# A change to a kernel

A Trainium2 kernel in raw Bass. Each change is traced through the code before it is run; then its result is given, and at the end why.

## The inputs

From the reference program:

~~~python
kernel_name = 'mk_early_fusion_d1_tok_img1024_r4_52950c'
~~~

The reference program's inputs, by name, type and shape:

~~~text
x: float32 [128, 3, 64, 64]
txt: float32 [128, 32, 256]
L0_tok_W: float32 [256, 768]
L0_tok_b: float32 [256]
L0_tok_pos_emb: float32 [16, 256]
L0_attn_W_qkv: float32 [256, 768]
L0_attn_b_qkv: float32 [768]
L0_attn_W_out: float32 [256, 256]
L0_attn_b_out: float32 [256]
L0_ffn_weight: float32 [256, 256]
L0_ffn_ln_gamma: float32 [256]
L0_ffn_ln_beta: float32 [256]
~~~

## The kernel

This version passes the check below.

~~~python
from contextlib import ExitStack
import concourse.bass as bass
from concourse import mybir
F32 = mybir.dt.float32
F16 = mybir.dt.float16
ALU = mybir.AluOpType
ACT = mybir.ActivationFunctionType
AX = mybir.AxisListType
P = 128
ST = 16
R = 3
J = 16
D = 16
S = R * J
SP2 = 64
E = 256
QKV = 3 * E
KT = E // P
KX = 768 // P
UNITS = 8
SLOTS = 8
SCALE = float(2 * E) ** -0.5
MASKED = -3.0e38
LN_EPS = 1e-5
FFN_LN_EPS = 1e-3
QB = 128.0
BOUND = float(E)
F16_TOP = 2.0 ** 15
TINY = 1e-30
CLIP = QB - 1e-5
def build(nc, x_patches, txt_whole, txt_part, tok_w, tok_b, pos, w_qkv, b_qkv, w_out, b_out, w_ffn,
          ln_gamma, ln_beta, out):
    with ExitStack() as ctx:
        def sb(name, shape, dt=F32):
            return ctx.enter_context(nc.sbuf_tensor(name, shape, dt))
        def sem(name):
            return ctx.enter_context(nc.semaphore(name))
        H = sb("H", [P, ST, R * E])
        XNT = sb("XNT", [P, ST, KT * R * P])
        wq_sb = sb("wq_sb", [P, KT, QKV])
        wo_sb = sb("wo_sb", [P, KT, E])
        wf_sb = sb("wf_sb", [P, KT, E])
        tw_sb = sb("tw_sb", [P, KX, E])
        bq_sb = sb("bq_sb", [P, QKV])
        bo_sb = sb("bo_sb", [P, E])
        posb = sb("posb", [P, E])
        gam = sb("gam", [P, KT])
        bet = sb("bet", [P, KT])
        mask = sb("mask", [P, S])
        ident = sb("ident", [P, P])
        half = sb("half", [P, R])
        pmax = sb("pmax", [P, ST])
        small = sb("small", [P, 32])
        xp = [sb(f"xp{i}", [P, KX, P]) for i in range(2)]
        emb = [sb(f"emb{i}", [P, E]) for i in range(2)]
        st1 = sb("st1", [P, R, 6])
        mv1 = sb("mv1", [P, R, 2])
        ve1 = sb("ve1", [P, R])
        rs1 = sb("rs1", [P, R])
        z1 = sb("z1", [P, R, E])
        hT = sb("hT", [P, KT, R * P])
        qkv = sb("qkv", [P, R, QKV])
        qp = sb("qp", [P, J, 32])
        kp = sb("kp", [P, J, 32])
        qT = [sb(f"qT{i}", [P, 32 * S]) for i in range(2)]
        kT = [sb(f"kT{i}", [P, 32 * S]) for i in range(2)]
        vT = [sb(f"vT{i}", [P, 64, D + 1]) for i in range(2)]
        Sm = [sb(f"Sm{i}", [P, SLOTS, S]) for i in range(2)]
        mx = [sb(f"mx{i}", [P, SLOTS]) for i in range(2)]
        Pr = [sb(f"Pr{i}", [P, SLOTS, SP2]) for i in range(2)]
        PT = [sb(f"PT{i}", [P, 4, P]) for i in range(2)]
        OT = sb("OT", [P, 32, S])
        O = sb("O", [P, S, 32])
        rc = sb("rc", [P, S])
        sa = sb("sa", [P, R, E])
        st2 = sb("st2", [P, R, 6])
        mv2 = sb("mv2", [P, R, 2])
        ve2 = sb("ve2", [P, R])
        rs2 = sb("rs2", [P, R])
        z2 = sb("z2", [P, R, E])
        saT = z2[:].rearrange("p r e -> p (r e)").rearrange("p (k m) -> p k m", k=KT)
        zero = z2[:, 0, 0:P]
        def halves(t):
            h = t[:].bitcast(F16)
            return h.rearrange("p (c w) -> p c w", w=2) if len(h.shape) == 2 else h.rearrange("p j (c w) -> p j c w", w=2)
        qp16, kp16 = halves(qp), halves(kp)
        qT16, kT16 = [halves(t) for t in qT], [halves(t) for t in kT]
        unscale = small[:, 22:23]
        psS = [ctx.enter_context(nc.psum_tensor(f"psS{i}", [P, SLOTS, SP2], F32)) for i in range(2)]
        psO = [ctx.enter_context(nc.psum_tensor(f"psO{i}", [P, 512], F32)) for i in range(2)]
        psP = ctx.enter_context(nc.psum_tensor("psP", [P, 4, P], F32))
        psA = [ctx.enter_context(nc.psum_tensor(f"psA{i}", [P, 512], F32)) for i in range(2)]
        psC = ctx.enter_context(nc.psum_tensor("psC", [P, 512], F32))
        w_tok, w_pos, w_q, w_o, w_ffn_in = sem("w_tok"), sem("w_pos"), sem("w_q"), sem("w_o"), sem("w_ffn_in")
        wq_max, wq_all, wq_sc = sem("wq_max"), sem("wq_all"), sem("wq_sc")
        s_pos, s_abs = sem("s_pos"), sem("s_abs")
        s_zero, s_one, s_const, s_prep, s_pool0 = sem("s_zero"), sem("s_one"), sem("s_const"), sem("s_prep"), sem("s_pool0")
        ld_x = [sem(f"ld_x{i}") for i in range(2)]
        ld_t = [sem(f"ld_t{i}") for i in range(2)]
        ld_e = [sem(f"ld_e{i}") for i in range(2)]
        e_mm, e_ev = sem("e_mm"), sem("e_ev")
        bn1, av1, pw1, r1, zz1 = sem("bn1"), sem("av1"), sem("pw1"), sem("r1"), sem("zz1")
        h_mm, h_ev = sem("h_mm"), sem("h_ev")
        q_mm, q_ev, qk_hi, qk_lo, qk_t = sem("q_mm"), sem("q_ev"), sem("qk_hi"), sem("qk_lo"), sem("qk_t")
        v_mm, v_ev = sem("v_mm"), sem("v_ev")
        s_mm, s_ev, s_max, s_sub, s_exp = sem("s_mm"), sem("s_ev"), sem("s_max"), sem("s_sub"), sem("s_exp")
        p_mm, p_ev, o_mm, o_ev = sem("p_mm"), sem("p_ev"), sem("o_mm"), sem("o_ev")
        o_t, o_rc, o_sa = sem("o_t"), sem("o_rc"), sem("o_sa")
        c_mm, c_ev, w_mm, w_ev, h_bias = sem("c_mm"), sem("c_ev"), sem("w_mm"), sem("w_ev"), sem("h_bias")
        bn2, av2, pw2, r2, zz2 = sem("bn2"), sem("av2"), sem("pw2"), sem("r2"), sem("zz2")
        t_mm, t_ev, a_max = sem("t_mm"), sem("t_ev"), sem("a_max")
        g_max, g_all, g_sc = sem("g_max"), sem("g_all"), sem("g_sc")
        x_sc, x_cl, y_mm, y_ev = sem("x_sc"), sem("x_cl"), sem("y_mm"), sem("y_ev")
        st_o = [sem(f"st_o{i}") for i in range(2)]
        ONES = 11
        def after(s, per, k):
            return s * per + k
        def alone(eng):
            eng.nop(nofuse=True)
        def A_bank(par, use):
            return psA[(par + use) % 2]
        def A_free(eng, s, use, emb=True):
            if use < 2 or (use == 2 and not emb):
                if not (isinstance(s, int) and s == 0):
                    eng.wait_ge(v_ev, after(s - 1, 4, 3 + use % 2))
            elif use == 2:
                eng.wait_ge(e_ev, after(s + 1, 1, 1))
            elif use < 5:
                eng.wait_ge(h_ev, after(s, 2, use - 2))
            elif use < 11:
                eng.wait_ge(q_ev, after(s, 6, use - 4))
            else:
                eng.wait_ge(v_ev, after(s, 4, use - 10))
        def unit(s, par, n, prev, cur):
            if n >= 0:
                return (s, par, n) if cur else None
            return (s - 1, 1 - par, n + UNITS) if prev else None
        def half_count(s, n):
            return s * 2 + n // 4
        def pe_iteration(pe, s, par, prev, cur, nxt, emb):
            for t in range(8):
                if cur:
                    pe_scores(pe, s, par, t, 0, prev)
                pe_stages(pe, s, par, prev, nxt, emb, t, 0)
                if cur:
                    pe_scores(pe, s, par, t, 1, prev)
                pe_stages(pe, s, par, prev, nxt, emb, t, 1)
                if u := unit(s, par, t - 2, prev, cur):
                    pe_values(pe, *u)
                pe_stages(pe, s, par, prev, nxt, emb, t, 2)
                if u := unit(s, par, t - 1, prev, cur):
                    pe_turn(pe, *u)
                pe_stages(pe, s, par, prev, nxt, emb, t, 3)
        def pe_scores(pe, s, par, t, part, prev):
            c, hh = t % 4, t // 4
            if part == 0:
                if t == 0:
                    pe.wait_ge(qk_t, after(s, 6, 6))
                if t >= 2 or prev:
                    pe.wait_ge(s_ev, after(s, 8, t - 1))
                alone(pe)
            for slot in range(4 * part, 4 * part + 4):
                for v in range(2):
                    g = 16 * hh + 2 * slot + v
                    for low in range(2):
                        mm = nc.tensor.matmul(psS[t % 2][64 * v:64 * v + S, slot, 0:S],
                                              qT16[par][32 * c:32 * c + 32, g * S:(g + 1) * S, 1],
                                              kT16[par][32 * c:32 * c + 32, g * S:(g + 1) * S, 1 - low],
                                              start=(low == 0), stop=(low == 1))
            if part == 1:
                mm.then_inc(s_mm, 1)
        def pe_turn(pe, us, up, un):
            pe.wait_ge(s_exp, after(us, 8, un + 1))
            if un > 0 or not (isinstance(us, int) and us == 0):
                pe.wait_ge(p_ev, after(us, 8, un))
            for k in range(4):
                mm = nc.tensor.transpose(psP[:, k, :], Pr[un % 2][:, 2 * k:2 * k + 2, :].rearrange("p a b -> p (a b)"),
                                         ident[:])
            mm.then_inc(p_mm, 1)
        def pe_values(pe, us, up, un):
            c, hh = un % 4, un // 4
            pe.wait_ge(p_ev, after(us, 8, un + 1))
            if un == 0:
                pe.wait_ge(v_ev, after(us, 4, 4))
            if c == 0 and not (isinstance(us, int) and us == 0 and hh == 0):
                pe.wait_ge(o_ev, half_count(us, un))
            alone(pe)
            for hu in range(2):
                for kk in range(4):
                    for v in range(2):
                        g = c * 16 + (4 * hh + kk) * 2 + v
                        mm = nc.tensor.matmul(psO[hu][32 * c:32 * c + D + 1, (2 * kk + v) * S:(2 * kk + v + 1) * S],
                                              vT[up][64 * hu:64 * hu + S, g, :],
                                              PT[un % 2][64 * hu:64 * hu + S, kk, 64 * v:64 * v + S],
                                              start=True, stop=True)
            mm.then_inc(o_mm, 1)
        EMBED = [(0, 1), (0, 3)]
        NORM = (1, 1)
        PROJECT = [(1, 3), (2, 1), (2, 2), (3, 0), (4, 1), (5, 1)]
        VALUES = [(6, 1), (7, 0)]
        OUTPUTS = [(2, 3), (3, 1)]
        PROJECT_OUT = [(3, 3), (4, 2), (5, 0)]
        NORM2 = [(6, 3), (7, 1)]
        def pe_stages(pe, s, par, prev, nxt, emb, t, part):
            at = (t, part)
            n, p = s + 1, 1 - par
            if emb and at in EMBED:
                pe_embed(pe, s + 2, par, EMBED.index(at))
            if nxt and at == NORM:
                pe_norm(pe, n, p, emb)
            if prev and at in OUTPUTS:
                pe_turn_outputs(pe, s - 1, OUTPUTS.index(at))
            if nxt and at in PROJECT:
                pe_project(pe, n, p, PROJECT.index(at) // 2, PROJECT.index(at) % 2)
            if nxt and at in VALUES:
                pe_turn_values(pe, n, p, VALUES.index(at))
            if prev and at in PROJECT_OUT:
                pe_project_out(pe, s - 1, PROJECT_OUT.index(at))
            if prev and at in NORM2:
                pe_turn_norm(pe, s - 1, NORM2.index(at))
        def pe_embed(pe, s, par, part):
            if part == 0:
                pe.wait_ge(ld_x[par], (s - par) * 8 + 16)
                if not (isinstance(s, int) and s == 0):
                    A_free(pe, s - 1, 0)
            for k in range(part * KX // 2, (part + 1) * KX // 2):
                mm = nc.tensor.matmul(A_bank(1 - par, 0)[:, 0:E], xp[par][:, k, :], tw_sb[:, k, :],
                                      start=(k == 0), stop=(k == KX - 1))
            if part == 1:
                mm.then_inc(e_mm, 1)
        def pe_norm(pe, s, par, emb):
            pe.wait_ge(zz1, after(s, 3, 3))
            for k in range(KT):
                A_free(pe, s, 1 + k, emb)
                for r in range(R):
                    mm = nc.tensor.transpose(A_bank(par, 1 + k)[:, r * P:(r + 1) * P], z1[:, r, k * P:(k + 1) * P],
                                             ident[:])
                mm.then_inc(h_mm, 1)
        def pe_project(pe, s, par, r, ch):
            if (r, ch) == (0, 0):
                pe.wait_ge(h_ev, after(s, 2, 2))
            A_free(pe, s, 3 + 2 * r + ch)
            for k in range(KT):
                mm = nc.tensor.matmul(A_bank(par, 3 + 2 * r + ch)[:, 0:384], hT[:, k, r * P:(r + 1) * P],
                                      wq_sb[:, k, ch * 384:(ch + 1) * 384], start=(k == 0), stop=(k == KT - 1))
            mm.then_inc(q_mm, 1)
        def pe_turn_values(pe, s, par, part):
            if part == 0:
                pe.wait_ge(q_ev, after(s, 6, 6))
            rows = qkv[:].rearrange("p r (j c) -> p (r j) c", c=S)
            for q in range(2 * part, 2 * part + 2):
                A_free(pe, s, 9 + q)
                alone(pe)
                for i in range(4):
                    mm = nc.tensor.transpose(A_bank(par, 9 + q)[0:S, i * P:(i + 1) * P], rows[:, :, 2 * D + 4 * q + i],
                                             ident[:])
                mm.then_inc(v_mm, 1)
        def pe_turn_outputs(pe, s, k):
            if k > 0:
                pe.wait_ge(c_ev, after(s, 2, 1))
            else:
                pe.wait_ge(o_sa, after(s, 1, 1))
                if not (isinstance(s, int) and s == 0):
                    pe.wait_ge(t_ev, after(s - 1, 2, 2))
            for r in range(R):
                mm = nc.tensor.transpose(psC[:, r * P:(r + 1) * P], sa[:, r, k * P:(k + 1) * P], ident[:])
            mm.then_inc(c_mm, 1)
        def pe_project_out(pe, s, r):
            pe.wait_ge(*((c_ev, after(s, 2, 2)) if r == 0 else (w_ev, after(s, 3, r))))
            for k in range(KT):
                mm = nc.tensor.matmul(psC[:, 0:E], saT[:, k, r * P:(r + 1) * P], wo_sb[:, k, :],
                                      start=(k == 0), stop=(k == KT - 1))
            mm.then_inc(w_mm, 1)
        def pe_turn_norm(pe, s, k):
            if k == 0:
                pe.wait_ge(zz2, after(s, 3, 3))
                pe.wait_ge(w_ev, after(s, 3, 3))
            else:
                pe.wait_ge(t_ev, after(s, 2, 1))
            for r in range(R):
                mm = nc.tensor.transpose(psC[:, r * P:(r + 1) * P], z2[:, r, k * P:(k + 1) * P], ident[:])
            mm.then_inc(t_mm, 1)
        def act_iteration(act, s, par, prev, cur, nxt, emb):
            n, p = s + 1, 1 - par
            for t in range(8):
                if nxt and t == 1:
                    act_norm1(act, n, p)
                if (u := unit(s, par, t - 2, prev, cur)) and u[2] % 4 == 3:
                    act_half(act, *u)
                if prev and t == 3:
                    act_outputs(act, s - 1, 1)
                if prev and t == 7:
                    act_norm2(act, s - 1, 0)
                if nxt and t == 7:
                    act_values(act, n, p, 1)
                if prev and t == 7:
                    act_norm2(act, s - 1, 1)
                if u := unit(s, par, t - 1, prev, cur):
                    us, up, un = u
                    act.wait_ge(p_mm, after(us, 8, un + 1))
                    if un >= 2 or not (isinstance(us, int) and us == 0):
                        act.wait_ge(o_mm, after(us, 8, un - 1))
                    nc.scalar.activation(PT[un % 2][:], psP[:], ACT.Copy).then_inc(p_ev, 1)
                if cur:
                    act.wait_ge(s_sub, after(s, 8, t + 1))
                    nc.scalar.activation(Pr[t % 2][:, :, 0:S], Pr[t % 2][:, :, 0:S], ACT.Exp).then_inc(s_exp, 1)
                if prev and t == 2:
                    act_outputs(act, s - 1, 0)
                if nxt and t in (2, 4, 5):
                    act_high(act, n, (2, 4, 5).index(t))
                if nxt and t == 6:
                    act_values(act, n, p, 0)
        def act_high(act, s, r):
            act.wait_ge(q_ev, after(s, 6, 2 * r + 2))
            if r > 0 or not (isinstance(s, int) and s == 0):
                act.wait_ge(qk_t, after(s, 6, 2 * r))
            rows = qkv[:, r, :].rearrange("p (j c) -> p j c", c=S)
            nc.scalar.activation(qp16[:, :, 0:D, 1], rows[:, :, 0:D], ACT.Copy).then_inc(qk_hi, 1)
            nc.scalar.activation(kp16[:, :, :, 1].rearrange("p j (u d) -> p j u d", u=2),
                                 rows[:, :, D:2 * D].unsqueeze(2).to_broadcast([P, J, 2, D]), ACT.Copy).then_inc(qk_hi, 1)
        def act_norm1(act, s, par):
            if not (isinstance(s, int) and s == 0):
                act.wait_ge(q_mm, after(s - 1, 6, 6))
            for k in range(KT):
                act.wait_ge(h_mm, after(s, 2, k + 1))
                nc.scalar.activation(hT[:, k, :], A_bank(par, 1 + k)[:, 0:R * P], ACT.Copy).then_inc(h_ev, 1)
        def act_values(act, s, par, part):
            if part == 0 and not (isinstance(s, int) and s < 2):
                act.wait_ge(o_mm, after(s - 2, 8, 8))
            for q in range(2 * part, 2 * part + 2):
                act.wait_ge(v_mm, after(s, 4, q + 1))
                src = A_bank(par, 9 + q)[0:S, :].rearrange("p (e g u v) -> p u g v e", e=4, u=2, v=2)
                for hu in range(2):
                    dst = vT[par][64 * hu:64 * hu + S, :, 4 * q:4 * q + 4].rearrange("p (g v) e -> p g v e", v=2)
                    a = nc.scalar.activation(dst, src[:, hu], ACT.Copy)
                a.then_inc(v_ev, 1)
        def act_half(act, us, up, un):
            hh = un // 4
            act.wait_ge(o_mm, after(us, 8, un + 1))
            if hh == 0 and not (isinstance(us, int) and us == 0):
                act.wait_ge(o_t, after(us - 1, 1, 1))
            for hu in range(2):
                dst = OT[:, 16 * hh:16 * hh + 16, :].rearrange("p (k u v) s -> p u k v s", u=2, v=2)[:, hu]
                src = psO[hu][:, 0:8 * S].rearrange("p (k v s) -> p k v s", k=4, v=2)
                a = nc.scalar.activation(dst, src, ACT.Copy)
            a.then_inc(o_ev, 1)
        def act_outputs(act, s, k):
            if k == 0 and not (isinstance(s, int) and s == 0):
                act.wait_ge(t_mm, after(s - 1, 2, 2))
            act.wait_ge(c_mm, after(s, 2, k + 1))
            nc.scalar.activation(saT[:, k, :], psC[:, 0:R * P], ACT.Copy).then_inc(c_ev, 1)
        def act_norm2(act, s, k):
            act.wait_ge(t_mm, after(s, 2, k + 1))
            dst = XNT[:, bass.ds(s, 1), k * R * P:(k + 1) * R * P]
            nc.scalar.activation(dst, psC[:, 0:R * P].unsqueeze(1), ACT.Identity, bias=bet[:, k:k + 1],
                                 scale=gam[:, k:k + 1]).then_inc(t_ev, 1)
        def pool_iteration(pool, s, par, prev, cur, nxt, emb):
            for t in range(8):
                if cur:
                    pool.wait_ge(s_max, after(s, 8, t + 1))
                    if t >= 2 or prev:
                        pool.wait_ge(p_mm, after(s, 8, t - 1))
                    nc.gpsimd.tensor_tensor(Pr[t % 2][:, :, 0:S], Sm[t % 2][:],
                                            mx[t % 2][:].unsqueeze(2).to_broadcast([P, SLOTS, S]),
                                            ALU.subtract).then_inc(s_sub, 1)
                if emb and t == 7:
                    power1(pool, s + 2)
                if nxt and t == 2:
                    pool.wait_ge(zz1, after(s + 1, 3, 3))
                    h = H[:, bass.ds(s + 1, 1), :].rearrange("p a (r e) -> p (a r) e", r=R)
                    nc.gpsimd.tensor_tensor(h, h, bo_sb[:].unsqueeze(1).to_broadcast([P, R, E]),
                                            ALU.add).then_inc(h_bias, 1)
                if prev and t == 5:
                    power(pool, s - 1, av2, mv2, ve2, 1.0 + FFN_LN_EPS, FFN_LN_EPS * LN_EPS, pw2, zz2, rs2, r2)
                if nxt and t in (3, 4, 6):
                    pool_low(pool, s + 1, (3, 4, 6).index(t))
        def pool_low(pool, s, r):
            rows = qkv[:, r, :].rearrange("p (j c) -> p j c", c=S)
            pool.wait_ge(qk_hi, after(s, 6, 2 * r + 2))
            nc.gpsimd.tensor_tensor(qp16[:, :, D:2 * D, 1], rows[:, :, 0:D], qp16[:, :, 0:D, 1],
                                    ALU.subtract).then_inc(qk_lo, 1)
            nc.gpsimd.tensor_tensor(kp16[:, :, :, 0].rearrange("p j (u d) -> p j u d", u=2),
                                    rows[:, :, D:2 * D].unsqueeze(2).to_broadcast([P, J, 2, D]),
                                    kp16[:, :, :, 1].rearrange("p j (u d) -> p j u d", u=2),
                                    ALU.subtract).then_inc(qk_lo, 1)
        def power1(pool, s):
            power(pool, s, av1, mv1, ve1, 1.0, LN_EPS, pw1, zz1, rs1, r1)
        def power(pool, s, av, mv, ve, a, b, done, used, rs, ready):
            pool.wait_ge(av, after(s, 3, 3))
            alone(pool)
            nc.gpsimd.tensor_scalar(ve[:], mv[:, :, 1], a, b, ALU.mult, ALU.add).then_inc(done, 1)
            pool.wait_ge(done, after(s, 1, 1))
            if not (isinstance(s, int) and s == 0):
                pool.wait_ge(used, after(s - 1, 3, 3))
            nc.gpsimd.tensor_tensor(rs[:], ve[:], half[:], ALU.pow).then_inc(ready, 1)
        def dve_iteration(dve, s, par, prev, cur, nxt, emb):
            n, p = s + 1, 1 - par
            for t in range(8):
                if cur:
                    dve.wait_ge(s_mm, after(s, 8, t + 1))
                    if t >= 2 or prev:
                        dve.wait_ge(s_sub, after(s, 8, t - 1))
                    nc.vector.scalar_tensor_tensor(Sm[t % 2][:], psS[t % 2][:, :, 0:S], unscale,
                                                   mask[:].unsqueeze(1).to_broadcast([P, SLOTS, S]),
                                                   ALU.mult, ALU.add).then_inc(s_ev, 1)
                    dve.wait_ge(s_ev, after(s, 8, t + 1))
                    nc.vector.tensor_reduce(mx[t % 2][:], Sm[t % 2][:], AX.X, ALU.max).then_inc(s_max, 1)
                if nxt and t == 0:
                    dve.wait_ge(r1, after(n, 1, 1))
                    if not (isinstance(s, int) and s == -1):
                        dve.wait_ge(h_mm, after(s, 2, 2))
                    for r in range(R):
                        nc.vector.tensor_scalar(z1[:, r, :].unsqueeze(1), H[:, bass.ds(n, 1), r * E:(r + 1) * E], mv1[:, r, 0:1],
                                                rs1[:, r:r + 1], ALU.subtract, ALU.mult).then_inc(zz1, 1)
                if emb and t == 0:
                    dve_embed(dve, s + 2, par)
                if prev and t == 1:
                    dve.wait_ge(o_ev, after(s - 1, 2, 2))
                    nc.vector.transpose(O[:], OT[:].rearrange("p g s -> p s g")).then_inc(o_t, 1)
                    dve.wait_ge(o_t, after(s - 1, 1, 1))
                    nc.vector.reciprocal(rc[:], O[:, :, D]).then_inc(o_rc, 1)
                if nxt and t == 2:
                    dve_project(dve, n, p, 0, 0)
                if prev and t == 2:
                    dve.wait_ge(o_rc, after(s - 1, 1, 1))
                    if not (isinstance(s, int) and s == 1):
                        dve.wait_ge(c_mm, after(s - 2, 2, 2))
                    nc.vector.tensor_tensor(sa[:].rearrange("p r (j e) -> p (r j) e", e=D), O[:, :, 0:D],
                                            rc[:].unsqueeze(2).to_broadcast([P, S, D]), ALU.mult).then_inc(o_sa, 1)
                if nxt and t == 2:
                    dve_project(dve, n, p, 0, 1)
                if nxt and t == 3:
                    dve_project(dve, n, p, 1, 0)
                    dve_project(dve, n, p, 1, 1)
                if prev and t == 4:
                    dve_residual(dve, s - 1, 0)
                if nxt and t == 4:
                    dve_turn(dve, n, p, 0)
                if nxt and t == 4:
                    dve_project(dve, n, p, 2, 0)
                if prev and t == 4:
                    dve_residual(dve, s - 1, 1)
                if prev and t == 5:
                    dve_residual(dve, s - 1, 2)
                if nxt and t == 5:
                    dve_project(dve, n, p, 2, 1)
                if prev and t == 5:
                    dve.wait_ge(w_ev, after(s - 1, 3, 3))
                    stats(dve, s - 1, st2, mv2, bn2, av2)
                if nxt and t == 5:
                    dve_turn(dve, n, p, 1)
                if prev and t == 6:
                    dve.wait_ge(r2, after(s - 1, 1, 1))
                    if not (isinstance(s, int) and s == 1):
                        dve.wait_ge(t_mm, after(s - 2, 2, 2))
                    for r in range(R):
                        nc.vector.tensor_scalar(z2[:, r, :].unsqueeze(1), H[:, bass.ds(s - 1, 1), r * E:(r + 1) * E],
                                                mv2[:, r, 0:1], rs2[:, r:r + 1], ALU.subtract, ALU.mult).then_inc(zz2, 1)
                if nxt and t == 7:
                    dve_turn(dve, n, p, 2)
                if emb and t == 7:
                    stats1(dve, s + 2, par)
                if prev and t == 7:
                    dve.wait_ge(t_ev, after(s - 1, 2, 2))
                    nc.vector.tensor_reduce(pmax[:, bass.ds(s - 1, 1)], XNT[:, bass.ds(s - 1, 1), :], AX.X, ALU.max,
                                            apply_absolute_value=True).then_inc(a_max, 1)
        def stats1(dve, s, par):
            dve.wait_ge(ld_e[par], (s - par) * 24 + 48)
            dve.wait_ge(ld_t[par], (s - par) * 16 + 32)
            stats(dve, s, st1, mv1, bn1, av1)
        def dve_embed(dve, s, par):
            dve.wait_ge(e_mm, after(s, 1, 1))
            if not (isinstance(s, int) and s < 2):
                dve.wait_ge(ld_e[par], (s - par) * 24)
            nc.vector.tensor_tensor(emb[par][:], A_bank(1 - par, 0)[:, 0:E], posb[:], ALU.add).then_inc(e_ev, 1)
        def dve_residual(dve, s, r):
            dve.wait_ge(w_mm, after(s, 3, r + 1))
            if r == 0:
                dve.wait_ge(h_bias, after(s, 1, 1))
            h = H[:, bass.ds(s, 1), r * E:(r + 1) * E]
            nc.vector.tensor_tensor(h, h, psC[:, 0:E].unsqueeze(1), ALU.add).then_inc(w_ev, 1)
        def dve_project(dve, s, par, r, ch):
            if (r, ch) == (0, 0) and not (isinstance(s, int) and s == 0):
                dve.wait_ge(v_mm, after(s - 1, 4, 4))
                dve.wait_ge(qk_lo, after(s - 1, 6, 6))
            dve.wait_ge(q_mm, after(s, 6, 2 * r + ch + 1))
            nc.vector.tensor_tensor(qkv[:, r, ch * 384:(ch + 1) * 384], A_bank(par, 3 + 2 * r + ch)[:, 0:384],
                                    bq_sb[:, ch * 384:(ch + 1) * 384], ALU.add).then_inc(q_ev, 1)
        def dve_turn(dve, s, par, r):
            if r == 0 and not (isinstance(s, int) and s < 2):
                dve.wait_ge(s_mm, after(s - 2, 8, 8))
            dve.wait_ge(qk_lo, after(s, 6, 2 * r + 2))
            for dst, src in ((qT[par], qp), (kT[par], kp)):
                view = dst[:].rearrange("p (g s) -> p s g", s=S)[:, r * J:(r + 1) * J, :]
                nc.vector.transpose(view, src[:]).then_inc(qk_t, 1)
        def stats(dve, s, st, mv, bn, av):
            alone(dve)
            for r in range(R):
                nc.vector.bn_stats(st[:, r, :], H[:, bass.ds(s, 1), r * E:(r + 1) * E]).then_inc(bn, 1)
            dve.wait_ge(bn, after(s, 3, 3))
            alone(dve)
            for r in range(R):
                nc.vector.bn_aggr(mv[:, r, :], st[:, r, :]).then_inc(av, 1)
        def load_x(sp, s, par):
            if not (isinstance(s, int) and s < 2):
                sp.wait_ge(e_mm, after(s - 2, 1, 1))
            sp.dma_start(xp[par][:].rearrange("p k m -> p (k m)").unsqueeze(1),
                         x_patches[bass.ds(s, 1)].rearrange("s p f -> p s f")).then_inc(ld_x[par], 16)
        def load_t(sp, s, par):
            if not (isinstance(s, int) and s < 2):
                sp.wait_ge(ld_t[par], (s - par) * 16)
            sp.dma_start(H[48:P, bass.ds(s, 1), :], txt_whole[bass.ds(s, 1)].rearrange("s p f -> p s f")).then_inc(ld_t[par], 16)
            sp.dma_start(H[40:48, bass.ds(s, 1), E:3 * E], txt_part[bass.ds(s, 1)].rearrange("s p f -> p s f")).then_inc(ld_t[par], 16)
        def place_e(sp, s, par):
            sp.wait_ge(e_ev, after(s, 1, 1))
            for r, (a, b) in enumerate(((0, 48), (48, 88), (88, 128))):
                sp.dma_start(H[0:b - a, bass.ds(s, 1), r * E:(r + 1) * E], emb[par][a:b, :].unsqueeze(1)).then_inc(ld_e[par], 16)
        def sp_iteration(sp, s, par, prev, cur, nxt, emb):
            if emb:
                if not (isinstance(s, int) and s + 3 >= ST):
                    load_x(sp, s + 3, 1 - par)
                load_t(sp, s + 2, par)
                place_e(sp, s + 2, par)
        def iterations(eng, iteration, after_first=None):
            iteration(eng, -1, 1, False, False, True, True)
            if after_first:
                after_first()
            iteration(eng, 0, 0, False, True, True, True)
            with eng.Fori(0, (ST - 4) // 2) as i:
                iteration(eng, i * 2 + 1, 1, True, True, True, True)
                iteration(eng, i * 2 + 2, 0, True, True, True, True)
            iteration(eng, ST - 3, 1, True, True, True, True)
            iteration(eng, ST - 2, 0, True, True, True, False)
            iteration(eng, ST - 1, 1, True, True, False, False)
            iteration(eng, ST, 0, True, False, False, False)
        xq = [xp[i][:].rearrange("p k m -> p (k m)")[:, 0:KT * R * P] for i in range(2)]
        ybanks = [psS[0], psS[1], psP, psA[0], psA[1], psC]
        ybank = [b[:].rearrange("p a b -> p (a b)") if len(b[:].shape) == 3 else b[:] for b in ybanks]
        def quantised(eng, one):
            for b in range(2):
                one(b, b)
            with eng.Fori(1, ST // 2) as i:
                for b in range(2):
                    one(i * 2 + b, b)
        with nc.Block() as block:
            @block.gpsimd
            def _(pool):
                nc.gpsimd.memset(zero, 0.0).then_inc(s_zero, 1)
                nc.gpsimd.memset(mask[:], 0.0).then_inc(s_zero, 1)
                pool.wait_ge(s_zero, 2)
                nc.gpsimd.affine_select(out=ident[:], in_=zero, compare_op=ALU.not_equal, fill=1.0, base=0,
                                        pattern=[[-1, P]], channel_multiplier=1).then_inc(s_const, 1)
                for v in range(2):
                    pool.wait_ge(s_const, v + 1)
                    m = mask[64 * v:64 * v + 64, :]
                    nc.gpsimd.affine_select(out=m, in_=m, compare_op=ALU.is_ge, fill=MASKED, base=0,
                                            pattern=[[-1, S]], channel_multiplier=1).then_inc(s_const, 1)
                def mean():
                    pool.wait_ge(s_abs, 1)
                    nc.gpsimd.partition_all_reduce(small[:, 1:2], small[:, 0:1], P,
                                                   bass.bass_isa.ReduceOp.add).then_inc(s_pool0, 1)
                pool.wait_ge(s_one, ONES)
                pool.wait_ge(s_const, 3)
                pool.wait_ge(wq_max, 4)
                nc.gpsimd.partition_all_reduce(small[:, 16:18], small[:, 12:14], P,
                                               bass.bass_isa.ReduceOp.max).then_inc(wq_all, 1)
                pool.wait_ge(wq_all, 1)
                pool.wait_ge(w_o, 16 * 2)
                power1(pool, 0)
                iterations(pool, pool_iteration, mean)
                pool.wait_ge(g_max, 1)
                nc.gpsimd.partition_all_reduce(small[:, 6:7], small[:, 5:6], P, bass.bass_isa.ReduceOp.max).then_inc(g_all, 1)
            @block.scalar
            def _(act):
                act.wait_ge(s_one, ONES)
                act.wait_ge(w_ffn_in, 16 * 3)
                iterations(act, act_iteration)
                act.wait_ge(g_sc, 3)
                def act_scale(s, b):
                    if not isinstance(s, int):
                        act.wait_ge(y_mm, s * 3 - 3)
                    nc.scalar.activation(xq[b].unsqueeze(1), XNT[:, bass.ds(s, 1), :], ACT.Identity, bias=small[:, 9:10],
                                         scale=small[:, 10:11]).then_inc(x_sc, 1)
                quantised(act, act_scale)
            @block.vector
            def _(dve):
                for b in range(2):
                    nc.vector.memset(psS[b][:], 0.0).then_inc(s_one, 1)
                    nc.vector.memset(Pr[b][:], 0.0).then_inc(s_one, 1)
                    nc.vector.memset(vT[b][:, :, D:D + 1], 1.0).then_inc(s_one, 1)
                    nc.vector.memset(psO[b][:], 0.0).then_inc(s_one, 1)
                nc.vector.memset(qp[:], 0.0).then_inc(s_one, 1)
                nc.vector.memset(half[:], -0.5).then_inc(s_one, 1)
                nc.vector.memset(small[:, 9:10], 0.0).then_inc(s_one, 1)
                dve.wait_ge(w_pos, 16 * 4)
                nc.vector.tensor_tensor(posb[:], posb[:], emb[1][:], ALU.add).then_inc(s_pos, 1)
                dve.wait_ge(s_pos, 1)
                dve_embed(dve, 0, 0)
                dve.wait_ge(w_q, 16 * 2)
                wq_parts = wq_sb[:].rearrange("p k (j g d) -> p (k j) g d", g=3, d=D)[:, :, 0:2, :]
                bq_parts = bq_sb[:].rearrange("p (j g d) -> p j g d", g=3, d=D)[:, :, 0:2, :]
                for i, (parts, largest) in enumerate(((wq_parts, small[:, 12:14]), (bq_parts, small[:, 14:16]))):
                    rows = O[:].rearrange("p s g -> p (s g)")[:, 0:parts.shape[1] * 2].rearrange("p (a g) -> p a g", g=2)
                    nc.vector.tensor_reduce(rows, parts, AX.X, ALU.max, apply_absolute_value=True).then_inc(wq_max, 1)
                    dve.wait_ge(wq_max, 2 * i + 1)
                    nc.vector.tensor_reduce(largest, rows.rearrange("p a g -> p g a"), AX.X, ALU.max).then_inc(wq_max, 1)
                    dve.wait_ge(wq_max, 2 * i + 2)
                stats1(dve, 0, 0)
                dve.wait_ge(wq_all, 1)
                nc.vector.scalar_tensor_tensor(small[:, 18:20], small[:, 16:18], BOUND, small[:, 14:16], ALU.mult,
                                               ALU.add).then_inc(wq_sc, 1)
                dve.wait_ge(wq_sc, 1)
                nc.vector.tensor_scalar(small[:, 24:26], small[:, 18:20], 1.0 / F16_TOP, TINY, ALU.mult,
                                        ALU.add).then_inc(wq_sc, 1)
                dve.wait_ge(wq_sc, 2)
                nc.vector.reciprocal(small[:, 20:22], small[:, 24:26]).then_inc(wq_sc, 1)
                nc.vector.scalar_tensor_tensor(unscale, small[:, 24:25], SCALE, small[:, 25:26], ALU.mult,
                                               ALU.mult).then_inc(wq_sc, 1)
                dve.wait_ge(wq_sc, 4)
                for g in range(2):
                    for parts in (wq_parts, bq_parts):
                        nc.vector.tensor_scalar(parts[:, :, g, :], parts[:, :, g, :], small[:, 20 + g:21 + g], None,
                                                ALU.mult).then_inc(wq_sc, 1)
                dve.wait_ge(wq_sc, 8)
                dve.wait_ge(s_const, 3)
                def weight_sum():
                    dve.wait_ge(w_ffn_in, 16 * 3)
                    nc.vector.tensor_reduce(small[:, 0:1], wf_sb[:].rearrange("p k n -> p (k n)"), AX.X, ALU.add,
                                            apply_absolute_value=True).then_inc(s_abs, 1)
                iterations(dve, dve_iteration, weight_sum)
                dve.wait_ge(a_max, ST)
                nc.vector.tensor_reduce(small[:, 5:6], pmax[:], AX.X, ALU.max).then_inc(g_max, 1)
                prep = [0]
                def step(ins):
                    prep[0] += 1
                    ins.then_inc(s_prep, 1)
                    dve.wait_ge(s_prep, prep[0])
                dve.wait_ge(s_pool0, 1)
                dve.wait_ge(q_mm, 6 * ST)
                step(nc.vector.tensor_scalar(small[:, 2:3], small[:, 1:2], 1.0 / (E * E), None, ALU.mult))
                step(nc.vector.tensor_scalar(small[:, 3:4], small[:, 2:3], 1e-5, 0.5, ALU.add, ALU.mult))
                step(nc.vector.tensor_scalar(small[:, 4:5], small[:, 3:4], -1.0, None, ALU.mult))
                flat = wf_sb[:].rearrange("p k n -> p (k n)")
                below = hT[:].rearrange("p k n -> p (k n)")[:, 0:KT * E]
                step(nc.vector.tensor_scalar(below, flat, small[:, 4:5], None, ALU.is_lt))
                step(nc.vector.scalar_tensor_tensor(flat, flat, small[:, 3:4], below, ALU.is_gt, ALU.subtract))
                dve.wait_ge(g_all, 1)
                nc.vector.reciprocal(small[:, 7:8], small[:, 6:7]).then_inc(g_sc, 1)
                nc.vector.tensor_scalar(small[:, 8:9], small[:, 6:7], small[:, 2:3], 1.0 / QB, ALU.mult,
                                        ALU.mult).then_inc(g_sc, 1)
                dve.wait_ge(g_sc, 2)
                nc.vector.tensor_scalar(small[:, 10:11], small[:, 7:8], QB, None, ALU.mult).then_inc(g_sc, 1)
                def dve_clip(s, b):
                    dve.wait_ge(x_sc, s + 1)
                    nc.vector.tensor_scalar(xq[b], xq[b], CLIP, -CLIP, ALU.min, ALU.max).then_inc(x_cl, 1)
                def dve_add(s, b):
                    h = H[:, bass.ds(s, 1), :]
                    for r in range(R):
                        dve.wait_ge(y_mm, s * 3 + r + 1)
                        nc.vector.scalar_tensor_tensor(h[:, :, r * E:(r + 1) * E], ybank[3 * b + r][:, 0:E].unsqueeze(1),
                                                       small[:, 8:9], h[:, :, r * E:(r + 1) * E],
                                                       ALU.mult, ALU.add).then_inc(y_ev, 1)
                dve_clip(0, 0)
                dve_clip(1, 1)
                dve_add(0, 0)
                with dve.Fori(1, ST // 2) as i:
                    dve_clip(i * 2, 0)
                    dve_add(i * 2 - 1, 1)
                    dve_clip(i * 2 + 1, 1)
                    dve_add(i * 2, 0)
                dve_add(ST - 1, 1)
            @block.tensor
            def _(pe):
                pe.wait_ge(w_tok, 16)
                pe_embed(pe, 0, 0, 0)
                pe_embed(pe, 0, 0, 1)
                pe.wait_ge(s_const, 1)
                pe.wait_ge(s_one, ONES)
                pe.wait_ge(wq_sc, 8)
                pe.wait_ge(w_o, 16 * 2)
                iterations(pe, pe_iteration)
                pe.wait_ge(s_ev, 8 * ST)
                pe.wait_ge(p_ev, 8 * ST)
                pe.wait_ge(v_ev, 4 * ST)
                pe.wait_ge(t_ev, 2 * ST)
                def pe_one(s, b):
                    pe.wait_ge(x_cl, s + 1)
                    for r in range(R):
                        if not isinstance(s, int):
                            pe.wait_ge(y_ev, s * 3 - 5 + r)
                        for k in range(KT):
                            mm = nc.tensor.matmul(ybank[3 * b + r][:, 0:E], xq[b][:, (k * R + r) * P:(k * R + r + 1) * P],
                                                  wf_sb[:, k, :], start=(k == 0), stop=(k == KT - 1))
                        mm.then_inc(y_mm, 1)
                quantised(pe, pe_one)
            @block.sync
            def _(sp):
                sp.dma_start(tw_sb[:], tok_w.rearrange("(k p) n -> p k n", p=P)).then_inc(w_tok, 16)
                load_x(sp, 0, 0)
                sp.dma_start(emb[1][:], tok_b.partition_broadcast(P)).then_inc(w_pos, 16)
                for r, (a, b) in enumerate(((0, 48), (48, 88), (88, 128))):
                    rows = pos[r:16:3, :]
                    sp.dma_start(posb[a:b, :], rows.unsqueeze(1).to_broadcast([(b - a) // 8, 8, E])).then_inc(w_pos, 16)
                load_t(sp, 0, 0)
                sp.dma_start(wq_sb[:], w_qkv.rearrange("(k p) n -> p k n", p=P)).then_inc(w_q, 16)
                load_x(sp, 1, 1)
                sp.dma_start(bq_sb[:], b_qkv.partition_broadcast(P)).then_inc(w_q, 16)
                sp.dma_start(wo_sb[:], w_out.rearrange("(k p) n -> p k n", p=P)).then_inc(w_o, 16)
                sp.dma_start(bo_sb[:], b_out.partition_broadcast(P)).then_inc(w_o, 16)
                place_e(sp, 0, 0)
                sp.dma_start(wf_sb[:], w_ffn.rearrange("(k p) n -> p k n", p=P)).then_inc(w_ffn_in, 16)
                with nc.allow_non_contiguous_dma(reason="256 values"):
                    sp.dma_start(gam[:], ln_gamma.rearrange("(k p) -> p k", p=P)).then_inc(w_ffn_in, 16)
                    sp.dma_start(bet[:], ln_beta.rearrange("(k p) -> p k", p=P)).then_inc(w_ffn_in, 16)
                iterations(sp, sp_iteration)
                with sp.Fori(0, ST // 2) as i:
                    for b in range(2):
                        s = i * 2 + b
                        sp.wait_ge(y_ev, s * 3 + 3)
                        sp.dma_start(out[bass.ds(s, 1)].rearrange("s p f -> p s f"),
                                     H[:, bass.ds(s, 1), :]).then_inc(st_o[b], 16)
                for b in range(2):
                    sp.wait_ge(st_o[b], 16 * (ST // 2))
def kernel(x, txt, L0_tok_W, L0_tok_b, L0_tok_pos_emb, L0_attn_W_qkv, L0_attn_b_qkv, L0_attn_W_out, L0_attn_b_out,
           L0_ffn_weight, L0_ffn_ln_gamma, L0_ffn_ln_beta):
    import numpy as np
    import concourse.bacc as bacc
    from concourse.bass_utils import run_bass_kernel_spmd
    p = np.ascontiguousarray(x).reshape(ST, 8, 3, 4, 16, 4, 16).transpose(2, 4, 6, 0, 3, 5, 1)
    p = p.reshape(KX, P, ST, 16, 8)
    order = [n for r in range(R) for n in range(r, 16, R)]
    p = np.ascontiguousarray(p[:, :, :, order].transpose(2, 1, 0, 3, 4)).reshape(ST, P, KX * P)
    t = np.ascontiguousarray(txt).reshape(ST, 8, 32 * E)
    whole = np.ascontiguousarray(t[:, :, 2 * E:].reshape(ST, 8, 10, R * E).transpose(0, 2, 1, 3)).reshape(ST, 80, R * E)
    part = np.ascontiguousarray(t[:, :, 0:2 * E])
    arrays = {
        "x_patches": p, "txt_whole": whole, "txt_part": part, "tok_w": np.ascontiguousarray(np.transpose(L0_tok_W)),
        "tok_b": L0_tok_b, "pos": L0_tok_pos_emb, "w_qkv": L0_attn_W_qkv, "b_qkv": L0_attn_b_qkv,
        "w_out": L0_attn_W_out, "b_out": L0_attn_b_out, "w_ffn": L0_ffn_weight, "ln_gamma": L0_ffn_ln_gamma,
        "ln_beta": L0_ffn_ln_beta,
    }
    arrays = {n: np.ascontiguousarray(a) for n, a in arrays.items()}
    nc = bacc.Bacc("TRN2", target_bir_lowering=False, num_devices=1)
    args = [nc.dram_tensor(n, a.shape, mybir.dt.from_np(a.dtype), kind="ExternalInput").ap() for n, a in arrays.items()]
    args.append(nc.dram_tensor("out", (ST, P, R * E), F32, kind="ExternalOutput").ap())
    build(nc, *args)
    got = run_bass_kernel_spmd(nc, [arrays], core_ids=[0]).results[0]["out"]
    return np.ascontiguousarray(np.reshape(got, (ST, 16, 8, R * E)).transpose(0, 2, 1, 3)).reshape(128, 48, E)
~~~

## The check

Each version is built for the chip and then run in the instruction-level simulator with its race detector on. The run must end, and the outputs must be finite and agree with the reference within bounds. A version can fail by a data race, a semaphore race, a deadlock, NaN or inf, wrong values, a read of memory that it has not written, or a refusal by the build. The simulator fills memory that was never written with NaN and refuses most reads of bytes that still belong to an earlier tile.

## Change 1, to the kernel above

~~~diff
--- before.py
+++ after.py
@@ -139,6 +139,7 @@
             return s * 2 + n // 4
         def pe_iteration(pe, s, par, prev, cur, nxt, emb):
             for t in range(8):
+                pe_stages(pe, s, par, prev, nxt, emb, t, -1)
                 if cur:
                     pe_scores(pe, s, par, t, 0, prev)
                 pe_stages(pe, s, par, prev, nxt, emb, t, 0)
@@ -194,13 +195,13 @@
                                               PT[un % 2][64 * hu:64 * hu + S, kk, 64 * v:64 * v + S],
                                               start=True, stop=True)
             mm.then_inc(o_mm, 1)
-        EMBED = [(0, 1), (0, 3)]
+        EMBED = [(0, -1), (0, 1)]
         NORM = (1, 1)
         PROJECT = [(1, 3), (2, 1), (2, 2), (3, 0), (4, 1), (5, 1)]
-        VALUES = [(6, 1), (7, 0)]
+        VALUES = [(6, 1), (6, 3)]
         OUTPUTS = [(2, 3), (3, 1)]
         PROJECT_OUT = [(3, 3), (4, 2), (5, 0)]
-        NORM2 = [(6, 3), (7, 1)]
+        NORM2 = [(7, 1), (7, 3)]
         def pe_stages(pe, s, par, prev, nxt, emb, t, part):
             at = (t, part)
             n, p = s + 1, 1 - par
@@ -289,27 +290,29 @@
                     act_half(act, *u)
                 if prev and t == 3:
                     act_outputs(act, s - 1, 1)
-                if prev and t == 7:
-                    act_norm2(act, s - 1, 0)
                 if nxt and t == 7:
                     act_values(act, n, p, 1)
                 if prev and t == 7:
-                    act_norm2(act, s - 1, 1)
+                    act_norm2(act, s - 1, 0)
+                if nxt and t == 4:
+                    act_high(act, n, 1)
                 if u := unit(s, par, t - 1, prev, cur):
                     us, up, un = u
                     act.wait_ge(p_mm, after(us, 8, un + 1))
                     if un >= 2 or not (isinstance(us, int) and us == 0):
                         act.wait_ge(o_mm, after(us, 8, un - 1))
                     nc.scalar.activation(PT[un % 2][:], psP[:], ACT.Copy).then_inc(p_ev, 1)
+                if prev and t == 7:
+                    act_norm2(act, s - 1, 1)
                 if cur:
                     act.wait_ge(s_sub, after(s, 8, t + 1))
                     nc.scalar.activation(Pr[t % 2][:, :, 0:S], Pr[t % 2][:, :, 0:S], ACT.Exp).then_inc(s_exp, 1)
                 if prev and t == 2:
                     act_outputs(act, s - 1, 0)
-                if nxt and t in (2, 4, 5):
-                    act_high(act, n, (2, 4, 5).index(t))
-                if nxt and t == 6:
+                if nxt and t == 5:
                     act_values(act, n, p, 0)
+                if nxt and t in (2, 5):
+                    act_high(act, n, t // 2)
         def act_high(act, s, r):
             act.wait_ge(q_ev, after(s, 6, 2 * r + 2))
             if r > 0 or not (isinstance(s, int) and s == 0):
~~~

### Trace

1. The hunks, in order.
- `pe_iteration`: a new call `pe_stages(..., t, -1)` before the first half of the scores of each t. Only an entry with part -1 can act there.
- `EMBED` moves from (0,1),(0,3) to (0,-1),(0,1). It touches psA, xp, `ld_x`, `e_mm` and the `v_ev` wait in `A_free`.
- `VALUES` second part moves from (7,0) to (6,3). It touches psA, qkv, `v_mm` and `v_ev`.
- `NORM2` moves from (6,3),(7,1) to (7,1),(7,3). It touches psC, z2, `t_mm`, `t_ev`, `zz2` and `w_ev`.
- ACT at t=7: `act_values` part 1 now comes first, then `act_norm2` 0, the PT copy, then `act_norm2` 1.
- ACT at t=4: `act_high(act, n, 1)` moves ahead of the PT copy.
- ACT: `act_values` part 0 moves from t=6 to t=5, ahead of the last `act_high`.
- ACT: the old `(2, 4, 5).index(t)` call becomes `act_high(act, n, t // 2)` for t in (2, 5). It touches qp16, kp16, `qk_hi`, `q_ev` and `qk_t`.

2. Embed on PE, first trip s=-1. `pe_embed(pe, 1, 1, 0)` waits `ld_x[1] >= (1-1)*8+16 = 16`, met by `load_x(sp, 1, 1)` in the SP prologue. `A_free(pe, 0, 0)` has use=0 and s=0, so it waits for nothing. The bank is `A_bank(0, 0)` = psA[0]. The prologue embed of step 0 used `A_bank(1, 0)` = psA[1], so its reader `dve_embed(dve, 0, 0)` is on another bank. A middle trip, s=5: `A_free(pe, 6, 0)` waits `v_ev >= 5*4+3... `, to be recomputed from `after(s - 1, 4, 3 + use % 2)` with s=6: 5*4+3 = 23.

3. Count 23 is the third value copy of step 5, made by `act_values` part 1 in iteration 4 at ACT t=7. That copy needs `v_mm` from PE at (6,3) of iteration 4, which is issued before PE reaches iteration 5. ACT places it ahead of the t=7 waits on `t_mm` and `p_mm`. So the earlier embed adds no cycle there. The last embed is in iteration 13 (ST-3) for step 15, and follows the same form.

4. Values at (6,3). `pe_turn_values` part 1 does q=2,3, with `A_free` uses 11 and 12. These wait `v_ev >= 4s+1` and `4s+2`, the copies of part 0. ACT issues part 0 at t=5, after Exp of t=5. It waits `v_mm >= 4n+1`, issued by PE at (6,1). Does PE need something from ACT after that point in order to get to (6,1)? With cur true, PE passes `pe_turn` at t=5 (needs `s_exp` for unit 4, already issued) and scores of t=6 (`s_ev` 5). `pe_turn_values` part 0 waits `q_ev >= 6n+6`. The last of those is `dve_project(2, 1)` at DVE t=5, which follows `dve_turn(0)` at t=4 and precedes `dve_turn(1)`. This chain leans on row block 0 and not on block 2, provided block 0 has been converted. Whether block 0 is converted is the next matter.

5. `act_high`, arithmetic of the new argument. The old mapping was 2→0, 4→1, 5→2. The new one: t=2 gives `2 // 2` = 1, t=4 gives the literal 1, t=5 gives `5 // 2` = 2. The calls are therefore r = 1, 1, 2, and r=0 is never called. Is this harmless, just an altered index, or does a wait depend on it? The function begins:
`act.wait_ge(q_ev, after(s, 6, 2 * r + 2))`
`if r > 0 or not (isinstance(s, int) and s == 0): act.wait_ge(qk_t, after(s, 6, 2 * r))`.

6. First trip, s=-1, n=0, ACT at t=2, r=1. The waits are `q_ev >= 4` and, because r > 0, `qk_t >= 2`. ACT before that point: `act_norm1(act, 0, 0)` at t=1 waits `h_mm` 1 and 2, and has no `q_mm` wait because s is 0. It completes and raises `h_ev` to 2.

7. Does `q_ev` reach 4? PE projects at (1,3), (2,1), (2,2), (3,0) for uses 3 to 6. Uses 3 and 4 need `h_ev` 1 and 2; uses 5 and 6 need `q_ev` 1 and 2. DVE runs `dve_project` (0,0), (0,1) at t=2 and (1,0), (1,1) at t=3, with no extra wait at step 0. So `q_ev` reaches 4 and the first wait is met.

8. Does `qk_t` reach 2? Its only increments are the two transposes in `dve_turn`. The first call is `dve_turn(dve, 0, 0, 0)` at DVE t=4, guarded by `dve.wait_ge(qk_lo, after(s, 6, 2 * r + 2))`, which is `qk_lo >= 2`. `qk_lo` is raised only in `pool_low`. The first call, at Pool t=3, opens with `pool.wait_ge(qk_hi, after(s, 6, 2 * r + 2))`, which is `qk_hi >= 2`. `qk_hi` is raised only by the two activations in `act_high`, after its waits. No earlier `act_high` exists in any prologue: the scalar block waits on `s_one` and `w_ffn_in`, then enters `iterations`. So `qk_hi` is 0.

9. The cycle is closed: ACT waits for `qk_t` 2, held by DVE waiting for `qk_lo` 2, held by Pool waiting for `qk_hi` 2, held by ACT. The Trainium skill's page "GPSIMD Engine Reference" is not needed to break a tie here, since each waiter blocks later work on its own in-order queue and no increment is in flight.

10. The other engines at that moment. DVE stops at t=4 before `dve_project(2, 0)`, so `q_ev` stays at 4. PE issues (4,1) and (5,1), whose `A_free` waits are `q_ev` 3 and 4, then stops in `pe_turn_values` at `q_ev >= 6`. SP in its first iterations loads step 1 and places its embedding, then waits on `e_ev` for step 2, which never comes. Nothing outside the cycle can raise `qk_t`.

11. Could another failure come first? Up to the hang, the reordered work executed is only the embed of step 1. Its bank psA[0] is read by `dve_embed` behind `e_mm` 2, and `pe_norm` takes psA[0] again (use 2) after `e_ev >= 2`. psA[1] (use 1) is guarded by `zz1 >= 3`, which DVE issues after `dve_embed(0)`; `z1` itself needs `r1`, which descends from `stats1`, itself behind the placed embedding of step 0. No unordered pair appears. Build legality: no operand shape or dtype changed, and t // 2 is in range for `qkv[:, r, :]`.

12. NORM2 at (7,1),(7,3) and the t=7 ACT order, briefly. `act_norm2` 0 needs `t_mm` from (7,1) and precedes the PT copy. PE at (7,3) waits `t_ev` of that, after `pe_turn`, and `act_norm2` 1 follows the copy. That order is consistent and is never reached.

13. Weighing: the fault is the index `t // 2` at t=2, which skips row block 0. It is certain on every schedule, occurs in the very first iteration, and no race or uninitialised read precedes it. The hang is met first. The forecast is a deadlock.

Verdict before the run: it deadlocks (chance of passing: 2 in 100).

### Result

The version deadlocked.

~~~text
DeadlockException: Deadlock detected!
simulate(): machine quiescent with 21 timeline(s) still parked — deadlock:
  core 0 I-1242: parked on SemWait { wait: SyncWait { sync_type: semaphore, id: 133, ant_name: Some("qk_lo"), wait_mode: sem_ge_imm, wait_value: Some(2), wait_reg: None }, receive_overhead_ns: 7 }
  core 0 I-2320: parked on SemWait { wait: SyncWait { sync_type: semaphore, id: 131, ant_name: Some("q_ev"), wait_mode: sem_ge_imm, wait_value: Some(6), wait_reg: None }, receive_overhead_ns: 12 }
  core 0 I-478: parked on SemWait { wait: SyncWait { sync_type: semaphore, id: 134, ant_name: Some("qk_t"), wait_mode: sem_ge_imm, wait_value: Some(2), wait_reg: None }, receive_overhead_ns: 8 }
[cut]
~~~

## Trying a fix

Steps 5 to 10 found it: the message parks `qk_lo` at 2, `q_ev` at 6 and `qk_t` at 2, as traced; the cut part likely holds Pool's `qk_hi` 2. The repair must make `act_high` convert block 0 at t=2 and keep block 2 at t=5.

~~~diff
--- before.py
+++ after.py
@@ -313,5 +313,5 @@
                     act_values(act, n, p, 0)
                 if nxt and t in (2, 5):
-                    act_high(act, n, t // 2)
+                    act_high(act, n, (2, 5).index(t) * 2)
         def act_high(act, s, r):
             act.wait_ge(q_ev, after(s, 6, 2 * r + 2))
~~~

The calls become r = 0, 1, 2. Block 0 waits for nothing on `qk_t` in the first trip, so `qk_hi` 2, `qk_lo` 2 and `qk_t` 2 follow in turn. The new risk is the hidden reordering: `act_values` part 0 ahead of block 2 needs `q_ev` 6, which rests on block 0 only, and `act_norm2` around the PT copy matches PE's order. No second cycle shows, so a pass is expected. Chance of passing: 93 in 100.

The patched version passed the check.

The patched version passed, but was not run on a chip. The patch cures the fault: row block 0 is converted again, and each row block has the waits it had before the change. It gives up no part of the change; the moved embedding, value and `act_norm2` orders ran together, none tested alone. The Pool wait that the try calls likely is a guess from the code at a left-out line. No other printed place carries the slip.

## Why change 1 failed

A wait at a count can end only if the increments it counts do not themselves wait for it; the code decides this, since no increment comes from outside the circle. Before the change, `(2, 4, 5).index(t)` gave 0 first, the one call that skips the `qk_t` wait at step 0. The Trainium skill's page "Debugging Trainium Hangs" names unsatisfiable semaphore waits as a cause, so a chip would hang too (not run).

The trace in hindsight. The forecast was right, and by the real cause. Step 5 decided it by evaluating `t // 2`; steps 6 to 9 followed the waits to the closed circle, and step 10 foresaw where PE would park. The failing run ended in the deadlock with no race reported before it. The patched version keeps the moved embed, values and `act_norm2` orders and passed, so the check accepts the orders argued in steps 3, 4 and 12, which the hang had kept from being run in full.

To carry over. When a call's index is rewritten as arithmetic on the loop counter, evaluate it for every trip and compare the list with the old one. A skipped first index can remove the one call exempt from a circular wait.
